# Masking of repeated token ids in late sorted tiles, with a longer tile-table build, in a gated cross-attention plus routed-expert kernel

A Trainium2 kernel in raw Bass, reviewed for correctness before it was run.

## The reference

~~~python
import numpy as np
import jax
import jax.numpy as jnp
def _softmax(x, axis=-1):
    return jax.nn.softmax(x, axis=axis)
def _gelu(x):
    return jax.nn.gelu(x, approximate=True)
def _silu(x):
    return jax.nn.silu(x)
def _sigmoid(x):
    return jax.nn.sigmoid(x)
def _layernorm(x, axis=-1, eps=1e-05):
    m = jnp.mean(x, axis=axis, keepdims=True)
    v = jnp.var(x, axis=axis, keepdims=True)
    return (x - m) / jnp.sqrt(v + eps)
def _scatter_add(tgt, idx, src, axis=0):
    return tgt.at[idx].add(src)
def _segment_sum(src, seg, n):
    return jax.ops.segment_sum(src, seg, n)
kernel_name = 'mk_flamingo_gated_d1_seqx_r8_543a25'
def setup_inputs(seed: int=0):
    np.random.seed(seed)
    _w = jnp.asarray
    def _rec_inputs():
        import jax
        import jax.numpy as jnp
        _rk = jax.random.key(seed)
        x = 7.22e-05 + 1 * jax.random.normal(jax.random.fold_in(_rk, 1), (128, 64, 128), jnp.float32)
        _lenS = 64 - jax.random.randint(jax.random.fold_in(_rk, 7), (128,), 0, max(1, 64 // 4) + 1, jnp.int32)
        _lenS2 = 64 - jax.random.randint(jax.random.fold_in(_rk, 8), (128,), 0, max(1, 64 // 4) + 1, jnp.int32)
        _ctx_1024P = jax.random.normal(jax.random.fold_in(_rk, 11), (128, 16, 128), jnp.float32)
        _ctx_1024c = jax.random.dirichlet(jax.random.fold_in(_rk, 511), 0.3 * jnp.ones((16,), jnp.float32), (128, 64))
        _ctx_1024t = jnp.einsum('bsk,bkd->bsd', _ctx_1024c, _ctx_1024P)
        _ctx_1024t = _ctx_1024t * jax.lax.rsqrt(jnp.mean(jnp.square(_ctx_1024t)) + 1e-12) * 0.953939
        ctx_1024 = 4.13588e-05 + 0.999923 * (_ctx_1024t + 0.3 * jax.random.normal(jax.random.fold_in(_rk, 611), (128, 64, 128), jnp.float32))
        _validS = jnp.arange(64)[None, :] < _lenS[:, None]
        _validS2 = jnp.arange(64)[None, :] < _lenS2[:, None]
        _causal = jnp.tril(jnp.ones((64, 64), dtype=bool))
        mask_BxSxS2_bk1 = jnp.broadcast_to(_validS2[:, None, :], (128, 64, 64))
        _g = jax.random.normal(jax.random.fold_in(_rk, 9001), (2, 1), jnp.float32)
        _g = jnp.sign(_g) * jnp.maximum(jnp.abs(_g), 1.0) + (_g == 0) * 1.0
        g_xattn = _g[0]
        g_ffn = _g[1]
        return (x, ctx_1024, mask_BxSxS2_bk1, g_xattn, g_ffn)
    x, ctx_1024, mask_BxSxS2_bk1, g_xattn, g_ffn = _rec_inputs()
    def _L0_xattn_setup():
        import jax, jax.numpy as jnp
        import numpy as np
        DIM_IN, DIM_Q, DIM_V = (128, 128, 128)
        B, S = (4, 256)
        NEG_INF = 1000000000.0
        key = jax.random.key(seed)
        ks = jax.random.split(key, 11)
        c_q = (6.0 / (DIM_IN + DIM_Q)) ** 0.5
        c_v = (6.0 / (DIM_IN + DIM_V)) ** 0.5
        b_bound = 1.0 / np.sqrt(DIM_IN)
        return {'query': jax.random.normal(ks[0], (B, S, DIM_IN), jnp.float32), 'key': jax.random.normal(ks[1], (B, S, DIM_IN), jnp.float32), 'value': jax.random.normal(ks[2], (B, S, DIM_IN), jnp.float32), 'mask': jax.random.randint(ks[3], (B, S, S), 0, 2).astype(bool), 'Wq': jax.random.uniform(ks[4], (DIM_Q, DIM_IN), jnp.float32, -c_q, c_q), 'bq': jax.random.uniform(ks[5], (DIM_Q,), jnp.float32, -b_bound, b_bound), 'Wk': jax.random.uniform(ks[6], (DIM_Q, DIM_IN), jnp.float32, -c_q, c_q), 'bk': jax.random.uniform(ks[7], (DIM_Q,), jnp.float32, -b_bound, b_bound), 'Wv': jax.random.uniform(ks[8], (DIM_V, DIM_IN), jnp.float32, -c_v, c_v), 'bv': jax.random.uniform(ks[9], (DIM_V,), jnp.float32, -b_bound, b_bound)}
    _L0_xattn_all = _L0_xattn_setup()
    _L0_xattn_in = {k: v for k, v in _L0_xattn_all.items() if k in ('Wq', 'bq', 'Wk', 'bk', 'Wv', 'bv')}
    del _L0_xattn_all
    def _L0_ffn_setup():
        import jax, jax.numpy as jnp
        import numpy as np
        NUM_EXPERTS = 8
        TOP_K = 2
        ROUTE_SCALE = 1.0
        DIM = 128
        HID = 128
        B, S = (2, 512)
        key = jax.random.key(seed)
        ks = jax.random.split(key, 9)
        sc = 0.05
        return {'x': jax.random.normal(ks[0], (B, S, DIM), dtype=jnp.float32), 'gate_w': jax.random.normal(ks[1], (NUM_EXPERTS, DIM), dtype=jnp.float32) * sc, 'w1': jax.random.normal(ks[2], (NUM_EXPERTS, HID, DIM), dtype=jnp.float32) * sc, 'w2': jax.random.normal(ks[3], (NUM_EXPERTS, DIM, HID), dtype=jnp.float32) * sc, 'w3': jax.random.normal(ks[4], (NUM_EXPERTS, HID, DIM), dtype=jnp.float32) * sc, 'sw1': jax.random.normal(ks[5], (HID, DIM), dtype=jnp.float32) * sc, 'sw2': jax.random.normal(ks[6], (DIM, HID), dtype=jnp.float32) * sc, 'sw3': jax.random.normal(ks[7], (HID, DIM), dtype=jnp.float32) * sc, 'expert_bias': jnp.zeros((NUM_EXPERTS,), dtype=jnp.float32)}
    _L0_ffn_all = _L0_ffn_setup()
    _L0_ffn_in = {k: v for k, v in _L0_ffn_all.items() if k in ('gate_w', 'w1', 'w2', 'w3', 'sw1', 'sw2', 'sw3', 'expert_bias')}
    del _L0_ffn_all
    return {'x': x, 'ctx_1024': ctx_1024, 'mask_BxSxS2_bk1': mask_BxSxS2_bk1, 'g_xattn': g_xattn, 'g_ffn': g_ffn, 'L0_xattn_Wq': _L0_xattn_in['Wq'], 'L0_xattn_bq': _L0_xattn_in['bq'], 'L0_xattn_Wk': _L0_xattn_in['Wk'], 'L0_xattn_bk': _L0_xattn_in['bk'], 'L0_xattn_Wv': _L0_xattn_in['Wv'], 'L0_xattn_bv': _L0_xattn_in['bv'], 'L0_ffn_gate_w': _L0_ffn_in['gate_w'], 'L0_ffn_w1': _L0_ffn_in['w1'], 'L0_ffn_w2': _L0_ffn_in['w2'], 'L0_ffn_w3': _L0_ffn_in['w3'], 'L0_ffn_sw1': _L0_ffn_in['sw1'], 'L0_ffn_sw2': _L0_ffn_in['sw2'], 'L0_ffn_sw3': _L0_ffn_in['sw3'], 'L0_ffn_expert_bias': _L0_ffn_in['expert_bias']}
def reference(x, ctx_1024, mask_BxSxS2_bk1, g_xattn, g_ffn, L0_xattn_Wq, L0_xattn_bq, L0_xattn_Wk, L0_xattn_bk, L0_xattn_Wv, L0_xattn_bv, L0_ffn_gate_w, L0_ffn_w1, L0_ffn_w2, L0_ffn_w3, L0_ffn_sw1, L0_ffn_sw2, L0_ffn_sw3, L0_ffn_expert_bias):
    import jax
    import jax.numpy as jnp
    def _L0_xattn_ref(query, key, value, mask, Wq, bq, Wk, bk, Wv, bv):
        import jax, jax.numpy as jnp
        import numpy as np
        DIM_IN, DIM_Q, DIM_V = (128, 128, 128)
        B, S = (4, 256)
        NEG_INF = 1000000000.0
        q = jnp.einsum('bsd,qd->bsq', query, Wq) + bq
        k = jnp.einsum('bsd,qd->bsq', key, Wk) + bk
        v = jnp.einsum('bsd,vd->bsv', value, Wv) + bv
        scale = 1.0 / jnp.sqrt(jnp.asarray(q.shape[-1], q.dtype))
        scores = jnp.einsum('bqd,bkd->bqk', q, k) * scale
        scores = jnp.where(mask, -NEG_INF, scores)
        affinity = jax.nn.softmax(scores, axis=-1)
        out = jnp.einsum('bqk,bkv->bqv', affinity, v)
        return out
    def _L0_ffn_ref(x, gate_w, w1, w2, w3, sw1, sw2, sw3, expert_bias):
        import jax, jax.numpy as jnp
        import numpy as np
        NUM_EXPERTS = 8
        TOP_K = 2
        ROUTE_SCALE = 1.0
        DIM = 128
        HID = 128
        B, S = (2, 512)
        bs, slen, dim = x.shape
        xf = x.reshape(-1, dim)
        scores = jax.nn.sigmoid((xf @ gate_w.T).astype(jnp.float32))
        _, sel = jax.lax.top_k(scores + expert_bias[None, :], TOP_K)
        top_scores = jnp.take_along_axis(scores, sel, axis=1) * ROUTE_SCALE
        flat_sel = sel.reshape(-1)
        order = jnp.argsort(flat_sel, stable=True)
        scores_sorted = top_scores.reshape(-1)[order]
        tok_idx = order // TOP_K
        expert_ids = flat_sel[order]
        routed = xf[tok_idx]
        routed = (routed.astype(jnp.float32) * scores_sorted[:, None]).astype(x.dtype)
        out_r = jnp.zeros_like(routed)
        for e in range(NUM_EXPERTS):
            m = (expert_ids == e)[:, None]
            h = jax.nn.silu(routed @ w1[e].T) * (routed @ w3[e].T)
            out_r = out_r + jnp.where(m, h @ w2[e].T, jnp.zeros((), routed.dtype))
        shared = jax.nn.silu(xf @ sw1.T) * (xf @ sw3.T) @ sw2.T
        out_r = (out_r.astype(jnp.float32) * scores_sorted[:, None]).astype(x.dtype)
        out = shared.at[tok_idx].add(out_r)
        return out.reshape(bs, slen, dim)
    x = x + jnp.tanh(g_xattn[0]) * _L0_xattn_ref(_layernorm(x, axis=-1), ctx_1024, ctx_1024, mask_BxSxS2_bk1, L0_xattn_Wq, L0_xattn_bq, L0_xattn_Wk, L0_xattn_bk, L0_xattn_Wv, L0_xattn_bv)
    x = x + jnp.tanh(g_ffn[0]) * _L0_ffn_ref(_layernorm(x, axis=-1), L0_ffn_gate_w, L0_ffn_w1, L0_ffn_w2, L0_ffn_w3, L0_ffn_sw1, L0_ffn_sw2, L0_ffn_sw3, L0_ffn_expert_bias)
    return x
_drawn_inputs = setup_inputs
def setup_inputs(seed=0):
    import zlib
    import numpy as np
    out = dict(_drawn_inputs(seed))
    spreads = {'L0_ffn_expert_bias': (0.0, 0.345)}
    factors = {'L0_xattn_bq': 5.395, 'L0_xattn_bk': 64.0, 'L0_ffn_gate_w': 3.495}
    for name, (base, spread) in spreads.items():
        noise = np.random.default_rng([zlib.crc32(name.encode()), seed]).standard_normal(out[name].shape)
        drawn = base * np.exp(spread * noise) if base else spread * noise
        out[name] = jnp.asarray(drawn.astype(out[name].dtype))
    for name, factor in factors.items():
        out[name] = (out[name] * factor).astype(out[name].dtype)
    return out
~~~

## The kernel before

This version failed with a data race:

~~~text
RaceCondition: Single-core race (core 0)
WRITE(out) without proper synchronization with prior op WRITE(out) that updates sent1 to 80, but this WRITE only waited on sent1 >= 64. Both are SDMA packets (numbered per (queue, engine) ring, over the whole run, in the order their producers registered them): prior is packet #84 on SWDGE queue 0 (qPoolDynamic) engine 14; current is packet #85 on SWDGE queue 0 (qPoolDynamic) engine 0: different SDMA engines of one queue, and nothing but a waited semaphore orders packets across engines. Remedy: wait the earlier DMA's semaphore before issuing the later one, or keep every packet of one destinatio [cut]
Prior Instruction I-11643 :  PL DMACopy out=[dt.float32@out_set:[[128, 8192], [1, 128]]] in=[dt.float32@y_sb_set+512:[[2048, 128], [1, 128]], dt.uint32@got_set+1316:[[4224, 128], [1, 1]], R[Pool_val_8191_11641]] queue=qPoolDynamic mode=Copy oob_is_err=False cce_op=AluOpType.bypass single_packet=False ant_dge_precooked=False  update:S[sent1]+=16
Current Instruction I-11647 :  PL DMACopy out=[dt.float32@out_set:[[128, 8192], [1, 128]]] in=[dt.float32@y_sb_set+640:[[2048, 128], [1, 128]], dt.uint32@got_set+1580:[[4224, 128], [1, 1]], R[Pool_val_8191_11645]] queue=qPoolDynamic mode=Copy oob_is_err=False cce_op=AluOpType.bypass single_packet=False ant_dge_precooked=False  update:S[sent1]+=16
~~~

Parts that the change does not touch are left out, as marked.

~~~python
from contextlib import ExitStack
import numpy as np
import concourse.bass as bass
from concourse import mybir
F32 = mybir.dt.float32
F32R = mybir.dt.float32r
U8 = mybir.dt.uint8
U32 = mybir.dt.uint32
I32 = mybir.dt.int32
ALU = mybir.AluOpType
ACT = mybir.ActivationFunctionType
X = mybir.AxisListType.X
P = 128
BATCHES, SEQ, DIM = 128, 64, 128
EXPERTS, TOP_K = 8, 2
TOKENS = BATCHES * SEQ
TILE = P
TILES = 4
GROUP = TILES * TILE
GROUPS = TOKENS // GROUP
ALL_TILES = GROUPS * TILES
PAIR = TILE // SEQ
EPS = 1e-5
SCALE = float(np.float32(1.0) / np.sqrt(np.float32(DIM)))
MASKED = -1e9
FAR = -3e38
PAIRS = EXPERTS * (EXPERTS - 1) // 2
REGION = TOKENS
RECORD = 264
X_AT, S_AT, Q_AT, ID_AT = DIM, 2 * DIM, 2 * DIM + 2, 2 * DIM + 4
SLOTS = 4
SORTED = TOKENS // TILE + PAIRS - 1
QUADS = -(-SORTED // 4)
EARLY_GROUPS = 12
EARLY = (EARLY_GROUPS * GROUP - PAIRS * (TILE - 1)) // TILE // 4 * 4
PARTS = ((0, EARLY), (EARLY, 4 * QUADS))
TABLE_OPS = 14
NOWHERE = TOKENS
ROUND = float(2 ** 23 * TILE)
WCOLS = 3 * DIM
SHARED_COLS = 3 * DIM + EXPERTS
STEPS = GROUPS + 7
NORM_STEPS = GROUPS + 5
BATCH = 2
ROUTES = [(10 - 2 + 2 * b, 10 - 1 + 2 * b, 10 + 2 * b) for b in range(5)] + [(18, 18, 19), (20, 20, 21), (22, None, None)]
COUNT_STEP = 20
N = TILES * BATCH
ROUTE_OPS = 28
COUNTED, ROUTED = 23, 28
# ... lines 50 to 60 left out
SCATTERS, LAST_SCATTERS = scatter_plan()
def norms_by(s):
    return TILES * (min(s + 1, GROUPS) + max(0, min(s - 4, GROUPS)))
def in_quad(q):
    return min(4, SORTED - 4 * q)
def slot_count(q):
    return sum(in_quad(k) for k in range(q % SLOTS, q + 1, SLOTS))
def build(nc, x, ctx_t, mask, w_qk, w_v, b_qk, bv_row, bias_row, gates, w_exp, w_sh, out):
    stack = ExitStack()
    with stack:
        def sb(name, shape, dt=F32):
            return stack.enter_context(nc.sbuf_tensor(name, shape, dt))
        def sem(name):
            return stack.enter_context(nc.semaphore(name))
# ... lines 75 to 77 left out
        scratch = nc.dram_tensor("scratch", (PAIRS * REGION + TILE, RECORD), F32, kind="Internal").ap()
# ... lines 79 to 91 left out
        minus = sb("minus", [P, P])
        ones_r, minus_r = sb("ones_r", [P, P], F32R), sb("minus_r", [P, P], F32R)
        restart = sb("restart", [P, PAIRS * N])
        own_half, gate_own = sb("own_half", [P, PAIR]), sb("gate_own", [P, PAIR])
        neg_half = sb("neg_half", [P, 2 * TILES])
        counts_i, counts_f = sb("counts_i", [P, 80], I32), sb("counts_f", [P, 80])
        desc, cat_id, cat_low, rank_of, steps_of = (counts_f[:, 0:8], counts_f[:, 8:36], counts_f[:, 36:64],
                                                    counts_f[:, 64:65], counts_f[:, 65:71])
        first_of = sb("first_of", [P, 6])
        blank = sb("blank", [P, RECORD])
        masked = sb("masked", [P, TILES, SEQ])
        mask_sb = sb("mask_sb", [P, ALL_TILES, SEQ], U8)
        ctx_in = ring("ctx_in", 4, [GROUP])
        stats, moments = ring("stats", 2, [2 * TILES, 6]), ring("moments", 2, [2 * TILES, 2])
        var_eps, rstd, nbias = ring("var_eps", 2, [2 * TILES]), ring("rstd", 2, [2 * TILES]), ring("nbias", 2, [2 * TILES])
        normed, nT = ring("normed", 2, [TILES, DIM]), ring("nT", 2, [GROUP])
        kT, vals = ring("kT", 2, [GROUP]), ring("vals", 3, [TILES, DIM])
        probs, diag, diagT = ring("probs", 2, [TILES, SEQ]), ring("diag", 2, [TILES, TILE]), ring("diagT", 2, [TILES, TILE])
        neg_max, row_sum, row_inv = ring("neg_max", 2, [TILES]), ring("row_sum", 2, [TILES]), ring("row_inv", 2, [TILES])
# ... lines 111 to 115 left out
        cat = sb("cat", [P, N])
        cat_hot, so_far = ring("cat_hot", 2, [PAIRS * N], F32R), ring("so_far", 2, [PAIRS * N], F32R)
        taken = sb("taken", [P, PAIRS * N])
        place = sb("place", [P, N])
        running = sb("running", [P, PAIRS], F32R)
        spot = sb("spot", [P, ALL_TILES], U32)
        first_le, facts = sb("first_le", [P, PAIRS, 6]), sb("facts", [P, 5, PAIRS])
        whole, tiles_of, ends, early_tiles = (sb(n, [P, PAIRS]) for n in ("whole", "tiles_of", "ends", "early_tiles"))
        le, own_cat, own_facts = sb("le", [P, PAIRS + 1]), sb("own_cat", [P, PAIRS]), sb("own_facts", [P, 5, PAIRS])
        mine, at_full, t_row = sb("mine", [P, 5]), sb("at_full", [P, 1]), sb("t_row", [P, 1])
        row_tab, w_tab = sb("row_tab", [1, 4 * QUADS], I32), sb("w_tab", [1, 4 * QUADS, 2], I32)
        sh_th, sh_act, sh_T = sb("sh_th", [P, GROUP]), sb("sh_act", [P, GROUP]), ring("sh_T", 2, [GROUP])
        got = ring("got", SLOTS, [4, RECORD])
        gT = ring("gT", 3, [TILE])
        act, hid, hT = ring("act", 3, [2, DIM]), ring("hid", 3, [2, DIM]), ring("hT", 3, [2, TILE])
        y_sb = ring("y_sb", SLOTS, [4, DIM])
        banks = [stack.enter_context(nc.psum_tensor(f"bank{i}", [P, GROUP], F32)) for i in range(8)]
        nT_bank, k_bank, v_bank, s_bank, dT_bank, at_bank, n2_bank, side_bank = banks
        gate_ps = n2_bank[:, :TILES * EXPERTS]
        up_banks, gate_banks = (k_bank, s_bank), (v_bank, dT_bank)
        hT_bank, y_bank, gT_bank = nT_bank, at_bank, n2_bank
        count_banks = (nT_bank, side_bank)
        x_in = [sem(f"x_in{g}") for g in range(GROUPS)]
        ctx_come = [sem(f"ctx_come{i}") for i in range(4)]
        small_in, mask_in, w_in, wsh_in, qk_in, v_in, gates_in = (
            sem(n) for n in ("small_in", "mask_in", "w_in", "wsh_in", "qk_in", "v_in", "gates_in"))
        ident_made, half_made, own_made, fill_made, ones_made, tri_made, iota_made, ids_made, blank_made, heads_blank, restart_made = (
            sem(n) for n in ("ident_made", "half_made", "own_made", "fill_made", "ones_made", "tri_made", "iota_made",
                             "ids_made", "blank_made", "heads_blank", "restart_made"))
        tanh_g, gate_own_made, wsh2_made, wq_made, fold_done, fold_made, split_made, count_made = (
            sem(n) for n in ("tanh_g", "gate_own_made", "wsh2_made", "wq_made", "fold_done", "fold_made", "split_made",
                             "count_made"))
        stats_made, moments_made, eps_added, rstd_made, nbias_made, normed_made, rec_made = (
            sem(n) for n in ("stats_made", "moments_made", "eps_added", "rstd_made", "nbias_made", "normed_made", "rec_made"))
        negated = sem("negated")
        nT_done, nT_made, k_done, v_done, k_made, v_made = (
            sem(n) for n in ("nT_done", "nT_made", "k_done", "v_done", "k_made", "v_made"))
        scores_done, scores_made, max_made, exp_made, inv_made, scale_made, diag_made = (
# ... lines 154 to 156 left out
        nT2_done, nT2_made, gates_done, th_made, route_made, pos_done = (
            sem(n) for n in ("nT2_done", "nT2_made", "gates_done", "th_made", "route_made", "pos_done"))
        recs_stored = [sem(f"recs_stored{k}") for k in range(2)]
        counts_done, facts_made, early_made, tabs_done, table_made = (
            sem(n) for n in ("counts_done", "facts_made", "early_made", "tabs_done", "table_made"))
        sh_up_done, sh_gate_done, sh_th_made, sh_act_made, sh_T_made, sh_down_done, sh_out_made = (
            sem(n) for n in ("sh_up_done", "sh_gate_done", "sh_th_made", "sh_act_made", "sh_T_made", "sh_down_done", "sh_out_made"))
        got_in = [sem(f"got_in{i}") for i in range(SLOTS)]
        sent = [sem(f"sent{i}") for i in range(SLOTS)]
        gT_done, gT_made, up_done, gate_done, act_made, hid_made, hT_done, hT_made, y_done, y_made = (
            sem(n) for n in ("gT_done", "gT_made", "up_done", "gate_done", "act_made", "hid_made", "hT_done", "hT_made",
                             "y_done", "y_made"))
        row_of = lambda g: rec[:, TILES * g:TILES * (g + 1), X_AT:X_AT + DIM]
        x_tiles = x.rearrange("(t p) d -> p t d", p=P)
        by_tile = lambda ap: ap[:, :].rearrange("p (t d) -> p t d", t=TILES)
        tile_at = lambda t: slice(t * TILE, (t + 1) * TILE)
        def sync(sp):
            def load_x(g):
                sp.dma_start(row_of(g), x_tiles[:, TILES * g:TILES * (g + 1), :]).then_inc(x_in[g], 16)
            def load_ctx(g):
                if g >= 4:
                    sp.wait_ge(k_done, g - 3)
                    sp.wait_ge(v_done, g - 3)
                sp.dma_start(ctx_in[g % 4], ctx_t[:, g * GROUP:(g + 1) * GROUP]).then_inc(ctx_come[g % 4], 16)
            regs = [sp.alloc_register(f"row{j}") for j in range(4)]
            def gather(q):
                if q >= SLOTS:
                    sp.wait_ge(sent[q % SLOTS], 16 * slot_count(q - SLOTS))
                sp.load(regs, row_tab[0:1, 4 * q:4 * q + 4])
                at = [sp.snap(r, min_val=0, max_val=PAIRS * REGION) for r in regs]
                for j in range(in_quad(q)):
                    sp.dma_start(got[q % SLOTS][:, j, :], scratch[bass.ds(at[j], TILE), :]).then_inc(got_in[q % SLOTS], 16)
            load_x(0)
            sp.dma_start(wqk[:, :], w_qk).then_inc(qk_in, 16)
            sp.dma_start(bqk[:, :], b_qk).then_inc(small_in, 16)
            sp.dma_start(bv[:, :], bv_row.to_broadcast([2, DIM])).then_inc(small_in, 16)
            load_ctx(0)
            sp.dma_start(wv[:, :], w_v).then_inc(v_in, 16)
            sp.dma_start(gate_in[:, :], gates.to_broadcast([P, 2])).then_inc(gates_in, 16)
            sp.dma_start(bias_all[:, :], bias_row.to_broadcast([P, EXPERTS])).then_inc(small_in, 16)
            load_x(1)
            load_ctx(1)
            sp.dma_start(mask_sb[:, :, :], mask).then_inc(mask_in, 16)
            sp.dma_start(wsh[:, :], w_sh).then_inc(wsh_in, 16)
            for g in range(2, GROUPS):
                load_x(g)
                load_ctx(g)
                if g == 3:
                    sp.wait_ge(blank_made, 2)
                    sp.dma_start(heads[:TILE], blank[:, :].unsqueeze(1).to_broadcast([P, PAIRS, RECORD])).then_inc(heads_blank, 16)
                    sp.dma_start(scratch[PAIRS * REGION:], blank[:, :]).then_inc(heads_blank, 16)
                if g == 4:
                    sp.dma_start(w[:, :, :], w_exp).then_inc(w_in, 16)
            for k, (lo, hi) in enumerate(PARTS):
                sp.wait_ge(table_made, TABLE_OPS * (k + 1))
                sp.wait_ge(recs_stored[k], 16 * TILES * (EARLY_GROUPS, GROUPS - EARLY_GROUPS)[k])
                for q in range(lo // 4, hi // 4):
                    gather(q)
            for q in range(QUADS - SLOTS, QUADS):
                sp.wait_ge(sent[q % SLOTS], 16 * slot_count(q))
        def tensor(pe):
            def attend(g):
                pe.wait_ge(diagT_made, g + 1)
                pe.wait_ge(v_made, g + 1)
# ... lines 221 to 224 left out
                for t in range(TILES):
                    done = pe.matmul(at_bank[:, tile_at(t)], diagT[g % 2][:, t, :], vals[g % 3][:, t, :], start=True, stop=True)
                done.then_inc(attn_done, 1)
            def turn_normed(g):
                pe.wait_ge(normed_made, TILES * (g + 1))
                if g:
                    pe.wait_ge(nT_made, g)
                for t in range(TILES):
                    done = pe.transpose(nT_bank[:, tile_at(t)], normed[g % 2][:, t, :], ident[:, :])
                done.then_inc(nT_done, 1)
            def make_scores(g):
                pe.wait_ge(nT_made, g + 1)
# ... lines 237 to 273 left out
            def turn_again(g):
# ... lines 275 to 277 left out
                for t in range(TILES):
                    done = pe.transpose(n2_bank[:, tile_at(t)], rec[:, TILES * g + t, :DIM], ident[:, :])
                done.then_inc(nT2_done, 1)
            def make_gates(g):
                pe.wait_ge(nT2_made, g + 1)
                if g == 0:
                    pe.wait_ge(wsh_in, 16)
                for t in range(TILES):
                    done = pe.matmul(gate_ps[:, t * EXPERTS:(t + 1) * EXPERTS], nT2[g % 2][:, tile_at(t)], wsh[:, 3 * DIM:],
                                     start=True, stop=True)
                done.then_inc(gates_done, 1)
            def find_places(b):
                by_cat = lambda ap: ap[:, :N * PAIRS].rearrange("p (c t) -> p c t", t=N)
# ... lines 291 to 296 left out
                if b:
                    done = pe.matmul(at, ones_r[:, :], running[:, :].unsqueeze(2).to_broadcast([P, PAIRS, N]), start=False, stop=True)
                done.then_inc(pos_done, 1)
            def count_records(k):
                pe.wait_ge(route_made, ROUTE_OPS * (EARLY_GROUPS // BATCH, len(ROUTES))[k])
                if k == 0:
                    pe.wait_ge(nT_made, GROUPS)
                pe.matmul(count_banks[k][:, 0:PAIRS], ones[:, :], running[:, :].bitcast(F32), start=True, stop=True).then_inc(counts_done, 1)
            def lay_table(k):
                n = PARTS[k][1] - PARTS[k][0]
                pe.wait_ge(table_made, TABLE_OPS * k + 12)
                for j, column in enumerate((t_row[:, :], mine[:, 2:3], mine[:, 3:4])):
                    done = pe.matmul(count_banks[k][0:1, 64 + j * n:64 + (j + 1) * n], column, ident[:, :n], start=True, stop=True)
                done.then_inc(tabs_done, 1)
            def shared_up(g):
                pe.wait_ge(nT2_made, g + 1)
                pe.wait_ge(k_made, min(g + 6, GROUPS))
                if g:
                    pe.wait_ge(sh_act_made, g)
                pe.matmul(up_banks[0][:, :], wsh[:, 0:DIM], nT2[g % 2], start=True, stop=True).then_inc(sh_up_done, 1)
            def shared_gate(g):
                pe.wait_ge(v_made, min(g + 6, GROUPS))
                if g:
                    pe.wait_ge(sh_T_made, g)
                pe.matmul(gate_banks[0][:, :], wsh[:, DIM:2 * DIM], nT2[g % 2], start=True, stop=True).then_inc(sh_gate_done, 1)
            def shared_down(g):
                pe.wait_ge(sh_T_made, g + 1)
# ... lines 324 to 328 left out
                for t in range(TILES):
                    done = pe.matmul(at_bank[:, tile_at(t)], sh_T[g % 2][:, tile_at(t)], wsh2[:, :], start=True, stop=True)
                done.then_inc(sh_down_done, 1)
            regs = [[pe.alloc_register(f"expert{k}_{j}") for j in range(4)] for k in range(2)]
            experts = {}
# ... lines 334 to 338 left out
            def turn_sorted(i):
                q = i // 4
                if i % 4 == 0:
                    pe.wait_ge(got_in[q % SLOTS], 16 * slot_count(q))
                pe.wait_ge(*(gT_made, i) if i else (th_made, GROUPS))
                pe.transpose(gT_bank[:, :TILE], got[q % SLOTS][:, i % 4, :DIM], ident[:, :]).then_inc(gT_done, 1)
            def layer1(i):
# ... lines 346 to 370 left out
            pe.matmul(at_bank[:, 0:DIM], wqk[:, DIM:], wq_c[:, :], start=True, stop=True)
            pe.matmul(at_bank[:, DIM:DIM + 1], wq_c[:, :], bqk[:, 1:2], start=True, stop=True).then_inc(fold_done, 1)
            pe.wait_ge(ident_made, 2)
            for s in range(STEPS):
                if 4 <= s < GROUPS + 4:
# ... lines 376 to 392 left out
                    make_gates(s - 6)
                    shared_gate(s - 6)
                for b, (_, _, placed_at) in enumerate(ROUTES):
                    if placed_at == s:
                        find_places(b)
                if s == COUNT_STEP:
                    count_records(0)
                if s == COUNT_STEP + 1:
                    lay_table(0)
            pe.wait_ge(table_made, TABLE_OPS)
            pe.wait_ge(w_in, 16)
            turn_sorted(0)
            turn_sorted(1)
            for i in range(SORTED + 2):
                if i == EARLY:
                    pe.wait_ge(table_made, 2 * TABLE_OPS)
                if i < SORTED:
                    if i % 2 == 0:
                        load_experts(i)
                    layer1(i)
                if i + 2 < SORTED:
                    turn_sorted(i + 2)
                if 1 <= i <= SORTED:
                    turn_hidden(i - 1)
                if i >= 2:
# ... lines 418 to 424 left out
        def scalar(ac):
# ... lines 426 to 439 left out
            def copy_sorted(i):
                ac.wait_ge(gT_done, i + 1)
                if i >= 3:
                    ac.wait_ge(gate_done, 2 * (i - 2))
# ... lines 444 to 516 left out
        def vector(dve):
# ... lines 518 to 602 left out
            def count_pairs(b):
# ... lines 604 to 609 left out
                dve.tensor_tensor(by_cat(cat_hot[b % 2]), cat_low.unsqueeze(2).to_broadcast(full),
                                  cat[:, :].unsqueeze(1).to_broadcast(full), ALU.is_equal).then_inc(route_made, 1)
                dve.wait_ge(route_made, past + 22)
                if b == 0:
                    dve.wait_ge(restart_made, 2)
                dve.tensor_tensor_scan(so_far[b % 2][:, :], restart[:, :], cat_hot[b % 2].bitcast(F32)[:, :], 0.0,
                                       ALU.mult, ALU.add).then_inc(route_made, 1)
            def place_tokens(b):
# ... lines 618 to 624 left out
                else:
                    dve.tensor_copy(running[:, :], last).then_inc(route_made, 1)
                dve.wait_ge(route_made, past + 24)
                dve.reduce_sum(place[:, :], taken[:, :].rearrange("p (c t) -> p t c", t=N), X).then_inc(route_made, 1)
                dve.wait_ge(route_made, past + 26)
                dve.scalar_tensor_tensor(place[:, :], cat[:, :], float(REGION), place[:, :], ALU.mult, ALU.add).then_inc(route_made, 1)
                dve.wait_ge(route_made, past + 27)
                dve.tensor_scalar(spot[:, N * b:N * (b + 1)], place[:, :], float((PAIRS - 1) * REGION), None, ALU.add).then_inc(route_made, 1)
            def count_tiles(k):
                count, past = count_banks[k][:, 0:PAIRS], TABLE_OPS * k
                up = (TILE - 1) / 2 if k else -(TILE - 1) / 2
                dve.wait_ge(counts_done, k + 1)
                dve.tensor_scalar(whole[:, :], count, up, ROUND, ALU.add, ALU.add).then_inc(table_made, 1)
                dve.tensor_scalar(facts[:, 0, :], count, float(-TILE), 0.0, ALU.add, ALU.max).then_inc(table_made, 1)
                dve.wait_ge(table_made, past + 1)
                dve.tensor_scalar(whole[:, :], whole[:, :], -ROUND, 1.0 / TILE, ALU.add, ALU.mult).then_inc(table_made, 1)
                dve.wait_ge(table_made, past + 3)
                if k:
                    dve.wait_ge(early_made, 3)
                    dve.tensor_tensor(tiles_of[:, :], whole[:, :], early_tiles[:, :], ALU.subtract).then_inc(table_made, 1)
                else:
                    dve.tensor_copy(tiles_of[:, :], whole[:, :]).then_inc(table_made, 1)
                dve.wait_ge(table_made, past + 4)
                dve.tensor_tensor_scan(ends[:, :], ones[:, :PAIRS], tiles_of[:, :], 0.0, ALU.mult, ALU.add).then_inc(table_made, 1)
                dve.wait_ge(table_made, past + 5)
                dve.tensor_tensor(facts[:, 4, :], ends[:, :], whole[:, :], ALU.subtract).then_inc(table_made, 1)
                dve.tensor_scalar(le[:, 1:], ends[:, :], rank_of, None, ALU.is_le).then_inc(table_made, 1)
            def describe_tiles(k):
                past, full = TABLE_OPS * k, [P, 5, PAIRS]
                dve.wait_ge(facts_made, 8)
                dve.wait_ge(table_made, past + 7)
                dve.tensor_tensor(own_cat[:, :], le[:, :PAIRS], le[:, 1:], ALU.subtract).then_inc(table_made, 1)
                dve.wait_ge(table_made, past + 8)
                dve.tensor_tensor(own_facts[:, :, :], facts[:, :, :], own_cat[:, :].unsqueeze(1).to_broadcast(full), ALU.mult).then_inc(table_made, 1)
                dve.wait_ge(table_made, past + 9)
                if k:
                    dve.wait_ge(tabs_done, 1)
                dve.reduce_sum(mine[:, :], own_facts[:, :, :], X).then_inc(table_made, 1)
                dve.wait_ge(table_made, past + 10)
                dve.tensor_scalar(at_full[:, :], mine[:, 4:5], rank_of, float(-TILE), ALU.subtract, ALU.mult).then_inc(table_made, 1)
                dve.wait_ge(table_made, past + 11)
                dve.scalar_tensor_tensor(t_row[:, :], at_full[:, :], mine[:, 0:1], mine[:, 1:2], ALU.min, ALU.add).then_inc(table_made, 1)
            def write_table(k):
                (lo, hi), n = PARTS[k], PARTS[k][1] - PARTS[k][0]
                at = lambda j, m: count_banks[k][0:1, 64 + j * n:64 + (j + m) * n]
                dve.wait_ge(tabs_done, k + 1)
                dve.tensor_scalar(row_tab[:, lo:hi], at(0, 1), float(PAIRS * REGION), None, ALU.add).then_inc(table_made, 1)
                dve.tensor_copy(w_tab[:, lo:hi, :], at(1, 2).rearrange("o (e t) -> o t e", e=2)).then_inc(table_made, 1)
            def note_early():
                dve.wait_ge(table_made, 6)
                dve.tensor_scalar(early_tiles[:, :], facts[:, 4, :], -1.0, float(EARLY), ALU.mult, ALU.add).then_inc(early_made, 1)
                dve.wait_ge(early_made, 1)
                dve.tensor_scalar(early_tiles[:, :], early_tiles[:, :], 0.0, None, ALU.max).then_inc(early_made, 1)
                dve.wait_ge(early_made, 2)
                dve.tensor_tensor(early_tiles[:, :], early_tiles[:, :], whole[:, :], ALU.min).then_inc(early_made, 1)
            def note_categories():
                full = [P, PAIRS, 6]
                first, second = facts[:, 2, :], facts[:, 3, :]
# ... lines 683 to 685 left out
                dve.tensor_scalar(facts[:, 1, :], cat_id, float(REGION), float(-PAIRS * REGION), ALU.mult, ALU.add).then_inc(facts_made, 1)
                dve.tensor_copy(le[:, 0:1], ones[:, 0:1]).then_inc(facts_made, 1)
                dve.wait_ge(facts_made, 3)
                dve.reduce_sum(first, first_le[:, :, :], X).then_inc(facts_made, 1)
# ... lines 690 to 695 left out
                dve.wait_ge(facts_made, 7)
                dve.tensor_scalar(second, second, 1.0, None, ALU.add).then_inc(facts_made, 1)
            def shared_hidden(g):
                dve.wait_ge(sh_th_made, g + 1)
                dve.scalar_tensor_tensor(sh_act[:, :], sh_th[:, :], 1.0, up_banks[0][:, :], ALU.add, ALU.mult).then_inc(sh_act_made, 1)
                dve.wait_ge(sh_act_made, g + 1)
                dve.wait_ge(sh_gate_done, g + 1)
                if g >= 2:
                    dve.wait_ge(sh_down_done, g - 1)
                dve.tensor_tensor(sh_T[g % 2], sh_act[:, :], gate_banks[0][:, :], ALU.mult).then_inc(sh_T_made, 1)
            def shared_result(g):
                dve.wait_ge(sh_down_done, g + 1)
                dve.wait_ge(rec_made, TILES * (g + 1))
                dve.tensor_tensor(row_of(g), row_of(g), by_tile(at_bank), ALU.add).then_inc(sh_out_made, 1)
            def copy_result(i):
                q = i // 4
                dve.wait_ge(y_done, i + 1)
                if i % 4 == 0 and q >= SLOTS:
                    dve.wait_ge(sent[q % SLOTS], 16 * slot_count(q - SLOTS))
                dve.tensor_tensor(y_sb[q % SLOTS][:, i % 4, :], y_bank[:, :DIM], got[q % SLOTS][:, i % 4, X_AT:X_AT + DIM], ALU.add).then_inc(y_made, 1)
            dve.wait_ge(qk_in, 16)
            dve.reduce_sum(wq_sum[:, :], wqk[:, :DIM], X).then_inc(wq_made, 1)
            dve.wait_ge(small_in, 48)
            dve.wait_ge(wq_made, 1)
            dve.tensor_tensor(wq_shift[:, 0:1], bqk[:, 0:1], wq_sum[:, :], ALU.subtract).then_inc(wq_made, 1)
            dve.wait_ge(wq_made, 2)
            dve.tensor_scalar(wq_shift[:, 1:2], wq_shift[:, 0:1], 1.0 / DIM, None, ALU.mult).then_inc(wq_made, 1)
            dve.wait_ge(wq_made, 3)
            dve.tensor_scalar(wq_c[:, :], wqk[:, :DIM], wq_shift[:, 1:2], None, ALU.add).then_inc(wq_made, 1)
            for s in range(STEPS):
                if 3 <= s < GROUPS + 3:
                    if s == 3:
                        dve.wait_ge(tanh_g, 1)
                        dve.wait_ge(own_made, 3)
                        dve.tensor_scalar(gate_own[:, :], own_half[:, :], gate_t[:, 0:1], None, ALU.mult).then_inc(gate_own_made, 1)
                        dve.wait_ge(gate_own_made, 1)
                    row_scales(s - 3)
# ... lines 733 to 740 left out
                if s == 0:
                    dve.wait_ge(ones_made, 1)
                    dve.wait_ge(tri_made, 2)
                    dve.tensor_copy(ones_r[:, :], ones[:, :]).then_inc(split_made, 1)
                    dve.tensor_copy(minus_r[:, :], minus[:, :]).then_inc(split_made, 1)
                    dve.wait_ge(iota_made, 6)
                    dve.wait_ge(small_in, 48)
                    dve.tensor_copy(bv_hi[:, :], bv[:, :]).then_inc(split_made, 1)
# ... lines 749 to 769 left out
                    if placed_at == s:
                        place_tokens(b)
                    if ranked_at == s:
                        rank_experts(b)
                    if weighed_at == s:
                        weigh_pair(b)
                        count_pairs(b)
            for i in range(SORTED + 2):
                if i < SORTED:
                    for e in range(2):
                        dve.wait_ge(act_made, 2 * i + e + 1)
                        dve.wait_ge(gate_done, 2 * (i + 1))
                        if i >= 3:
                            dve.wait_ge(hT_done, i - 2)
                        dve.scalar_tensor_tensor(hid[i % 3][:, e, :], gate_banks[i % 2][:, tile_at(e)],
                                                 got[i // 4 % SLOTS][:, i % 4, Q_AT + e:Q_AT + e + 1], act[i % 3][:, e, :],
                                                 ALU.mult, ALU.mult).then_inc(hid_made, 1)
                if i >= 2:
                    copy_result(i - 2)
# ... lines 789 to 800 left out
        def gpsimd(pool):
            def norm_rstd(s):
# ... lines 803 to 807 left out
                if s >= 7:
                    pool.wait_ge(rec_made, TILES * (s - 6))
                pool.tensor_scalar(var_eps[i][:, at], moments[i][:, at, 1], EPS, None, ALU.add).then_inc(eps_added, 1)
                pool.tensor_scalar(nbias[i][:, at], moments[i][:, at, 0], -1.0, None, ALU.mult).then_inc(negated, 1)
                pool.wait_ge(eps_added, s + 1)
                pool.tensor_tensor(rstd[i][:, at], var_eps[i][:, at], neg_half[:, at], ALU.pow).then_inc(rstd_made, 1)
# ... lines 814 to 823 left out
            def send_record(b, t):
# ... lines 825 to 828 left out
                pool.indirect_dma_start(scratch, bass.IndirectOffsetOnAxis(spot[:, t:t + 1], 0), rec[:, t, :], None,
                                        bounds_check=PAIRS * REGION - 1, oob_is_err=False).then_inc(recs_stored[t >= TILES * EARLY_GROUPS], 16)
            pool.memset(ident[:, :], 0.0).then_inc(ident_made, 1)
            pool.wait_ge(ident_made, 1)
            pool.affine_select(out=ident[:, :], in_=ident[:, :], compare_op=ALU.not_equal, fill=1.0, base=0, pattern=[[-1, P]],
                               channel_multiplier=1).then_inc(ident_made, 1)
            pool.memset(neg_half[:, :], -0.5).then_inc(half_made, 1)
            pool.memset(ones[:, :], 1.0).then_inc(ones_made, 1)
            pool.memset(minus[:, :], -1.0).then_inc(tri_made, 1)
            pool.memset(own_half[:, :], 1.0).then_inc(own_made, 1)
            pool.wait_ge(own_made, 1)
            for b, (base, step) in enumerate(((SEQ - 1, -1), (-SEQ, 1))):
                pool.affine_select(out=own_half[:, b:b + 1], in_=own_half[:, b:b + 1], compare_op=ALU.is_ge, fill=0.0, base=base,
                                   pattern=[[0, 1]], channel_multiplier=step).then_inc(own_made, 1)
            pool.memset(masked[:, :, :], MASKED).then_inc(fill_made, 1)
            pool.wait_ge(half_made, 1)
            norm_rstd(0)
            pool.wait_ge(ones_made, 1)
            pool.wait_ge(tri_made, 1)
            pool.affine_select(out=minus[:, :], in_=minus[:, :], compare_op=ALU.is_ge, fill=0.0, base=0, pattern=[[-1, P]],
                               channel_multiplier=1).then_inc(tri_made, 1)
            pool.iota(counts_i[:, 0:8], [[-1, EXPERTS]], base=EXPERTS, channel_multiplier=0).then_inc(iota_made, 1)
            pool.iota(counts_i[:, 8:36], [[1, PAIRS]], base=0, channel_multiplier=0).then_inc(iota_made, 1)
            pool.iota(counts_i[:, 36:64], [[1, PAIRS]], base=1 - PAIRS, channel_multiplier=0).then_inc(iota_made, 1)
            pool.iota(counts_i[:, 64:65], [[1, 1]], base=0, channel_multiplier=1).then_inc(iota_made, 1)
            pool.iota(counts_i[:, 65:71], [[1, 6]], base=1, channel_multiplier=0).then_inc(iota_made, 1)
            pool.iota(counts_i[:, 71:72], [[1, 1]], base=0, channel_multiplier=-1).then_inc(iota_made, 1)
            pool.memset(rec[:, :, ID_AT:], 0.0).then_inc(ids_made, 1)
            pool.memset(restart[:, :], 1.0).then_inc(restart_made, 1)
            pool.wait_ge(restart_made, 1)
            pool.memset(restart[:, :].rearrange("p (c t) -> p c t", t=N)[:, :, 0], 0.0).then_inc(restart_made, 1)
            pool.memset(blank[:, :], 0.0).then_inc(blank_made, 1)
            pool.wait_ge(blank_made, 1)
            pool.iota(blank[:, ID_AT:ID_AT + 1].bitcast(U32), [[0, 1]], base=NOWHERE, channel_multiplier=0).then_inc(blank_made, 1)
            pool.wait_ge(ids_made, 1)
            pool.iota(rec[:, :, ID_AT].bitcast(U32), [[TILE, ALL_TILES]], base=0, channel_multiplier=1).then_inc(ids_made, 1)
            pool.wait_ge(ids_made, 2)
            pool.wait_ge(blank_made, 2)
            for s in range(STEPS):
                if 3 <= s < GROUPS + 3:
                    spread_probs(s - 3)
                for b, t in SCATTERS[s][0]:
                    send_record(b, t)
                if 1 <= s < NORM_STEPS:
# ... lines 873 to 875 left out
                    pool.wait_ge(wsh_in, 16)
                    pool.tensor_scalar(wsh2[:, :], wsh[:, 2 * DIM:3 * DIM], gate_t[:, 1:2], 0.5, ALU.mult, ALU.mult).then_inc(wsh2_made, 1)
                for b, t in SCATTERS[s][1]:
                    send_record(b, t)
            for b, t in LAST_SCATTERS:
                send_record(b, t)
            for i in range(SORTED):
                q = i // 4
                pool.wait_ge(y_made, i + 1)
                pool.indirect_dma_start(out, bass.IndirectOffsetOnAxis(got[q % SLOTS][:, i % 4, ID_AT:ID_AT + 1].bitcast(U32), 0),
                                        y_sb[q % SLOTS][:, i % 4, :], None, bounds_check=TOKENS - 1,
                                        oob_is_err=False).then_inc(sent[q % SLOTS], 16)
        block = stack.enter_context(nc.Block())
        block.sync(sync)
        block.tensor(tensor)
        block.vector(vector)
        block.scalar(scalar)
        block.gpsimd(gpsimd)
def kernel(**inputs):
# ... lines 895 to 914 left out
    aps = [nc.dram_tensor(k, v.shape, mybir.dt.from_np(v.dtype), kind="ExternalInput").ap() for k, v in arrays.items()]
    out = nc.dram_tensor("out", (TOKENS, DIM), F32, kind="ExternalOutput").ap()
# ... lines 917 to 920 left out
~~~

## The change

The last tile of a category is shifted back so that it ends on the category's last record, which makes it repeat rows of the tile before it. The change computes, for each late tile, how many leading rows are repeats (`low`), spreads that over all partitions with one more matmul, and compares it with the partition number to get the mask `pad`. After each late quad is gathered, `fix_ids` overwrites the ids of the repeated rows with `NOWHERE`, so the bounds check drops them. Each output row is then written by one scatter only, and the scatters need no ordering among themselves.

~~~diff
--- before.py
+++ after.py
@@ -33,9 +33,9 @@
 QUADS = -(-SORTED // 4)
 EARLY_GROUPS = 12
 EARLY = (EARLY_GROUPS * GROUP - PAIRS * (TILE - 1)) // TILE // 4 * 4
 PARTS = ((0, EARLY), (EARLY, 4 * QUADS))
-TABLE_OPS = 14
+TABLE_OPS = (0, 14, 14 + 17)
 NOWHERE = TOKENS
 ROUND = float(2 ** 23 * TILE)
 WCOLS = 3 * DIM
 SHARED_COLS = 3 * DIM + EXPERTS
@@ -97,8 +97,9 @@
         counts_i, counts_f = sb("counts_i", [P, 80], I32), sb("counts_f", [P, 80])
         desc, cat_id, cat_low, rank_of, steps_of = (counts_f[:, 0:8], counts_f[:, 8:36], counts_f[:, 36:64],
                                                     counts_f[:, 64:65], counts_f[:, 65:71])
         first_of = sb("first_of", [P, 6])
+        nowhere = sb("nowhere", [P, 4], U32)
         blank = sb("blank", [P, RECORD])
         masked = sb("masked", [P, TILES, SEQ])
         mask_sb = sb("mask_sb", [P, ALL_TILES, SEQ], U8)
         ctx_in = ring("ctx_in", 4, [GROUP])
@@ -121,9 +122,10 @@
         spot = sb("spot", [P, ALL_TILES], U32)
         first_le, facts = sb("first_le", [P, PAIRS, 6]), sb("facts", [P, 5, PAIRS])
         whole, tiles_of, ends, early_tiles = (sb(n, [P, PAIRS]) for n in ("whole", "tiles_of", "ends", "early_tiles"))
         le, own_cat, own_facts = sb("le", [P, PAIRS + 1]), sb("own_cat", [P, PAIRS]), sb("own_facts", [P, 5, PAIRS])
-        mine, at_full, t_row = sb("mine", [P, 5]), sb("at_full", [P, 1]), sb("t_row", [P, 1])
+        mine, at_full, t_row, low = sb("mine", [P, 5]), sb("at_full", [P, 1]), sb("t_row", [P, 1]), sb("low", [P, 1])
+        low_bc, pad = sb("low_bc", [P, P]), sb("pad", [P, 4 * QUADS], U8)
         row_tab, w_tab = sb("row_tab", [1, 4 * QUADS], I32), sb("w_tab", [1, 4 * QUADS, 2], I32)
         sh_th, sh_act, sh_T = sb("sh_th", [P, GROUP]), sb("sh_act", [P, GROUP]), ring("sh_T", 2, [GROUP])
         got = ring("got", SLOTS, [4, RECORD])
         gT = ring("gT", 3, [TILE])
@@ -138,11 +140,11 @@
         x_in = [sem(f"x_in{g}") for g in range(GROUPS)]
         ctx_come = [sem(f"ctx_come{i}") for i in range(4)]
         small_in, mask_in, w_in, wsh_in, qk_in, v_in, gates_in = (
             sem(n) for n in ("small_in", "mask_in", "w_in", "wsh_in", "qk_in", "v_in", "gates_in"))
-        ident_made, half_made, own_made, fill_made, ones_made, tri_made, iota_made, ids_made, blank_made, heads_blank, restart_made = (
+        ident_made, half_made, own_made, fill_made, ones_made, tri_made, iota_made, ids_made, nowhere_made, blank_made, heads_blank, restart_made = (
             sem(n) for n in ("ident_made", "half_made", "own_made", "fill_made", "ones_made", "tri_made", "iota_made",
-                             "ids_made", "blank_made", "heads_blank", "restart_made"))
+                             "ids_made", "nowhere_made", "blank_made", "heads_blank", "restart_made"))
         tanh_g, gate_own_made, wsh2_made, wq_made, fold_done, fold_made, split_made, count_made = (
             sem(n) for n in ("tanh_g", "gate_own_made", "wsh2_made", "wq_made", "fold_done", "fold_made", "split_made",
                              "count_made"))
         stats_made, moments_made, eps_added, rstd_made, nbias_made, normed_made, rec_made = (
@@ -162,10 +164,10 @@
         sh_up_done, sh_gate_done, sh_th_made, sh_act_made, sh_T_made, sh_down_done, sh_out_made = (
             sem(n) for n in ("sh_up_done", "sh_gate_done", "sh_th_made", "sh_act_made", "sh_T_made", "sh_down_done", "sh_out_made"))
         got_in = [sem(f"got_in{i}") for i in range(SLOTS)]
         sent = [sem(f"sent{i}") for i in range(SLOTS)]
-        gT_done, gT_made, up_done, gate_done, act_made, hid_made, hT_done, hT_made, y_done, y_made = (
-            sem(n) for n in ("gT_done", "gT_made", "up_done", "gate_done", "act_made", "hid_made", "hT_done", "hT_made",
+        ids_fixed, gT_done, gT_made, up_done, gate_done, act_made, hid_made, hT_done, hT_made, y_done, y_made = (
+            sem(n) for n in ("ids_fixed", "gT_done", "gT_made", "up_done", "gate_done", "act_made", "hid_made", "hT_done", "hT_made",
                              "y_done", "y_made"))
         row_of = lambda g: rec[:, TILES * g:TILES * (g + 1), X_AT:X_AT + DIM]
         x_tiles = x.rearrange("(t p) d -> p t d", p=P)
         by_tile = lambda ap: ap[:, :].rearrange("p (t d) -> p t d", t=TILES)
@@ -207,9 +209,9 @@
                     sp.dma_start(scratch[PAIRS * REGION:], blank[:, :]).then_inc(heads_blank, 16)
                 if g == 4:
                     sp.dma_start(w[:, :, :], w_exp).then_inc(w_in, 16)
             for k, (lo, hi) in enumerate(PARTS):
-                sp.wait_ge(table_made, TABLE_OPS * (k + 1))
+                sp.wait_ge(table_made, TABLE_OPS[k + 1])
                 sp.wait_ge(recs_stored[k], 16 * TILES * (EARLY_GROUPS, GROUPS - EARLY_GROUPS)[k])
                 for q in range(lo // 4, hi // 4):
                     gather(q)
             for q in range(QUADS - SLOTS, QUADS):
@@ -303,11 +305,14 @@
                     pe.wait_ge(nT_made, GROUPS)
                 pe.matmul(count_banks[k][:, 0:PAIRS], ones[:, :], running[:, :].bitcast(F32), start=True, stop=True).then_inc(counts_done, 1)
             def lay_table(k):
                 n = PARTS[k][1] - PARTS[k][0]
-                pe.wait_ge(table_made, TABLE_OPS * k + 12)
+                pe.wait_ge(table_made, TABLE_OPS[k] + 12)
                 for j, column in enumerate((t_row[:, :], mine[:, 2:3], mine[:, 3:4])):
                     done = pe.matmul(count_banks[k][0:1, 64 + j * n:64 + (j + 1) * n], column, ident[:, :n], start=True, stop=True)
+                if k:
+                    pe.wait_ge(table_made, TABLE_OPS[k] + 14)
+                    done = pe.matmul(count_banks[k][:, 64 + 3 * n:64 + 4 * n], low_bc[:, :], ident[:, :n], start=True, stop=True)
                 done.then_inc(tabs_done, 1)
             def shared_up(g):
                 pe.wait_ge(nT2_made, g + 1)
                 pe.wait_ge(k_made, min(g + 6, GROUPS))
@@ -398,15 +403,15 @@
                 if s == COUNT_STEP:
                     count_records(0)
                 if s == COUNT_STEP + 1:
                     lay_table(0)
-            pe.wait_ge(table_made, TABLE_OPS)
+            pe.wait_ge(table_made, TABLE_OPS[1])
             pe.wait_ge(w_in, 16)
             turn_sorted(0)
             turn_sorted(1)
             for i in range(SORTED + 2):
                 if i == EARLY:
-                    pe.wait_ge(table_made, 2 * TABLE_OPS)
+                    pe.wait_ge(table_made, TABLE_OPS[2])
                 if i < SORTED:
                     if i % 2 == 0:
                         load_experts(i)
                     layer1(i)
@@ -630,9 +635,9 @@
                 dve.scalar_tensor_tensor(place[:, :], cat[:, :], float(REGION), place[:, :], ALU.mult, ALU.add).then_inc(route_made, 1)
                 dve.wait_ge(route_made, past + 27)
                 dve.tensor_scalar(spot[:, N * b:N * (b + 1)], place[:, :], float((PAIRS - 1) * REGION), None, ALU.add).then_inc(route_made, 1)
             def count_tiles(k):
-                count, past = count_banks[k][:, 0:PAIRS], TABLE_OPS * k
+                count, past = count_banks[k][:, 0:PAIRS], TABLE_OPS[k]
                 up = (TILE - 1) / 2 if k else -(TILE - 1) / 2
                 dve.wait_ge(counts_done, k + 1)
                 dve.tensor_scalar(whole[:, :], count, up, ROUND, ALU.add, ALU.add).then_inc(table_made, 1)
                 dve.tensor_scalar(facts[:, 0, :], count, float(-TILE), 0.0, ALU.add, ALU.max).then_inc(table_made, 1)
@@ -649,9 +654,9 @@
                 dve.wait_ge(table_made, past + 5)
                 dve.tensor_tensor(facts[:, 4, :], ends[:, :], whole[:, :], ALU.subtract).then_inc(table_made, 1)
                 dve.tensor_scalar(le[:, 1:], ends[:, :], rank_of, None, ALU.is_le).then_inc(table_made, 1)
             def describe_tiles(k):
-                past, full = TABLE_OPS * k, [P, 5, PAIRS]
+                past, full = TABLE_OPS[k], [P, 5, PAIRS]
                 dve.wait_ge(facts_made, 8)
                 dve.wait_ge(table_made, past + 7)
                 dve.tensor_tensor(own_cat[:, :], le[:, :PAIRS], le[:, 1:], ALU.subtract).then_inc(table_made, 1)
                 dve.wait_ge(table_made, past + 8)
@@ -663,14 +668,21 @@
                 dve.wait_ge(table_made, past + 10)
                 dve.tensor_scalar(at_full[:, :], mine[:, 4:5], rank_of, float(-TILE), ALU.subtract, ALU.mult).then_inc(table_made, 1)
                 dve.wait_ge(table_made, past + 11)
                 dve.scalar_tensor_tensor(t_row[:, :], at_full[:, :], mine[:, 0:1], mine[:, 1:2], ALU.min, ALU.add).then_inc(table_made, 1)
+                if k:
+                    dve.tensor_scalar(low[:, :], at_full[:, :], mine[:, 0:1], 0.0, ALU.subtract, ALU.max).then_inc(table_made, 1)
+                    dve.wait_ge(table_made, past + 13)
+                    dve.tensor_scalar(low_bc[:, :], ones[:, :], low[:, :], None, ALU.mult).then_inc(table_made, 1)
             def write_table(k):
                 (lo, hi), n = PARTS[k], PARTS[k][1] - PARTS[k][0]
                 at = lambda j, m: count_banks[k][0:1, 64 + j * n:64 + (j + m) * n]
                 dve.wait_ge(tabs_done, k + 1)
                 dve.tensor_scalar(row_tab[:, lo:hi], at(0, 1), float(PAIRS * REGION), None, ALU.add).then_inc(table_made, 1)
                 dve.tensor_copy(w_tab[:, lo:hi, :], at(1, 2).rearrange("o (e t) -> o t e", e=2)).then_inc(table_made, 1)
+                if k:
+                    at = count_banks[k][:, 64 + 3 * n:64 + 4 * n]
+                    dve.tensor_scalar(pad[:, lo:hi], at, rank_of, None, ALU.is_gt).then_inc(table_made, 1)
             def note_early():
                 dve.wait_ge(table_made, 6)
                 dve.tensor_scalar(early_tiles[:, :], facts[:, 4, :], -1.0, float(EARLY), ALU.mult, ALU.add).then_inc(early_made, 1)
                 dve.wait_ge(early_made, 1)
@@ -706,8 +718,12 @@
             def shared_result(g):
                 dve.wait_ge(sh_down_done, g + 1)
                 dve.wait_ge(rec_made, TILES * (g + 1))
                 dve.tensor_tensor(row_of(g), row_of(g), by_tile(at_bank), ALU.add).then_inc(sh_out_made, 1)
+            def fix_ids(q):
+                n = in_quad(q)
+                dve.wait_ge(got_in[q % SLOTS], 16 * slot_count(q))
+                dve.copy_predicated(got[q % SLOTS][:, :n, ID_AT].bitcast(U32), pad[:, 4 * q:4 * q + n], nowhere[:, :n]).then_inc(ids_fixed, 1)
             def copy_result(i):
                 q = i // 4
                 dve.wait_ge(y_done, i + 1)
                 if i % 4 == 0 and q >= SLOTS:
@@ -775,8 +791,13 @@
                         weigh_pair(b)
                         count_pairs(b)
             for i in range(SORTED + 2):
                 if i < SORTED:
+                    if i % 4 == 0 and i >= EARLY:
+                        if i == EARLY:
+                            dve.wait_ge(nowhere_made, 1)
+                            dve.wait_ge(table_made, TABLE_OPS[2])
+                        fix_ids(i // 4)
                     for e in range(2):
                         dve.wait_ge(act_made, 2 * i + e + 1)
                         dve.wait_ge(gate_done, 2 * (i + 1))
                         if i >= 3:
@@ -859,8 +880,9 @@
             pool.memset(restart[:, :].rearrange("p (c t) -> p c t", t=N)[:, :, 0], 0.0).then_inc(restart_made, 1)
             pool.memset(blank[:, :], 0.0).then_inc(blank_made, 1)
             pool.wait_ge(blank_made, 1)
             pool.iota(blank[:, ID_AT:ID_AT + 1].bitcast(U32), [[0, 1]], base=NOWHERE, channel_multiplier=0).then_inc(blank_made, 1)
+            pool.iota(nowhere[:, :], [[0, 4]], base=NOWHERE, channel_multiplier=0).then_inc(nowhere_made, 1)
             pool.wait_ge(ids_made, 1)
             pool.iota(rec[:, :, ID_AT].bitcast(U32), [[TILE, ALL_TILES]], base=0, channel_multiplier=1).then_inc(ids_made, 1)
             pool.wait_ge(ids_made, 2)
             pool.wait_ge(blank_made, 2)
@@ -881,8 +903,10 @@
                 send_record(b, t)
             for i in range(SORTED):
                 q = i // 4
                 pool.wait_ge(y_made, i + 1)
+                if i >= EARLY:
+                    pool.wait_ge(ids_fixed, q + 1 - EARLY // 4)
                 pool.indirect_dma_start(out, bass.IndirectOffsetOnAxis(got[q % SLOTS][:, i % 4, ID_AT:ID_AT + 1].bitcast(U32), 0),
                                         y_sb[q % SLOTS][:, i % 4, :], None, bounds_check=TOKENS - 1,
                                         oob_is_err=False).then_inc(sent[q % SLOTS], 16)
         block = stack.enter_context(nc.Block())
~~~

## The check

The check is the build for the chip, then a run in the instruction-level simulator with its race detector on. The run must end, and the outputs must be finite and agree with the reference within bounds. The ways it can end:

A. it passes
B. a data race: two accesses to the same memory (SBUF, PSUM or DRAM) that nothing orders, a PSUM bank conflict among them
C. a semaphore race: a wait that different increments can meet, or an increment or clear that is not ordered with a wait and can change what the wait sees
D. deadlock or hang: instructions wait on each other for ever, whether the build finds the cycle, the simulator stops, or the run times out
E. NaN or inf turns up in an output or on the way
F. wrong values: finite, but they differ from the reference by more than the check allows
G. a read of memory that was never written or still holds another tile's data, or an access out of bounds
H. the build refuses the kernel: no space, an operand or instruction that the hardware rules do not allow, or a check of the builder such as low-precision accumulation
I. the chip stops the program with an error

## The review, before the run

**Table counts.** For k=1, `count_tiles` gives 7 increments. `describe_tiles` gives 5 plus `low` and `low_bc`, which makes 14. `write_table` gives 3, which makes 17. `TABLE_OPS = (0, 14, 31)` matches, and so do the PE waits at 14+12 and 14+14. `low` runs after the `past + 11` wait, so `at_full` and `mine` are ready. Safe.

**PSUM.** n = 92-20 = 72, so the new matmul fills columns 280:352 of `side_bank`, within 512. It is a single start/stop group. By the PSUM page, `first_mm` clears bits and not data, so the three earlier rows survive. VectorE reads only after `tabs_done` reaches 2, now raised by the last matmul. Safe.

**Mask layout.** `low_bc.T @ ident[:, :n]` puts low[j] in column j on every partition, and `rank_of` is the partition number. Columns 20..91 of `pad` are written, and `fix_ids` reads 20..90. Safe.

**got slots.** `fix_ids(q)` waits for the full `got_in` count and touches only column `ID_AT`. PE and the other VectorE reads use other columns. The scatter waits `ids_fixed >= q + 1 - 5`, and quads 5..22 raise it in order. The next gather waits `sent`, which follows that scatter. No race or cycle found.

**VectorE wait at i == EARLY.** The engine waits on its own `table_made`. `turn_sorted(20)` already blocked PE at i=18 on the late gather. The late table must therefore precede this point in VectorE order. Safe.

**Dtypes.** Ids up to 8192 are exact. A U32 bitcast of a strided column is already used on `rec`. The operand forms of `copy_predicated` are not visible elsewhere, so a small build risk stays.

**Repeats.** With integer tile counts, `low = max(at_full - max(count-128, 0), 0)` is exactly the overlap. Unused ranks have zero facts and are masked. This closes the reported race.

**Least trusted: the tile counts that feed `at_full` and `low`.** For k=0, `whole` is floor(count/128), formed as `(count - 63.5) + ROUND` with `ROUND` = 2^30. The fp32 spacing is 128 above 2^30 but 64 below it. For count = 0 the sum 2^30 - 63.5 rounds to 2^30 - 64, so `whole` becomes -0.5. Every early count of 31 or less does this; from 32 up it rounds to 0.

`note_early` clamps with `max(…, 0.0)` first and then takes `ALU.min` with `whole`, so `early_tiles` stays -0.5. In the late part `tiles_of = whole - early_tiles` is then ceil + 0.5.

Take a category with 10 early and 14 total records, with integer start s:
- `ends` = s+1.5 and `facts[:, 4]` = s+0.5.
- Rank s gets `at_full` = -64, so it gathers 64 rows from the unfilled tail of the preceding region. Only each region's first 128 rows are blanked.

Let the next category have 300 records and no early tile:
- It starts at s+1.5 and owns ranks s+2..s+4, with `at_full` 64, 192, 320 and row starts 64, 172, 172.
- `low` is 0, 20, 148, so the third tile is masked whole.
- Its rows 0..63 are in no tile, and 64 rows of `out` are never written.

Are such categories likely? Logits have a spread near 2 and pass through a sigmoid. The biases have a spread of 0.345, so about 1.0 between the extreme experts. Pairs of the two lowest experts should get almost none of 6144 tokens, while 32 is only 0.5%. Very likely several of the 28 pairs fall below it.

The old run reached tile 20 without overlap. That says the first 20 tiles were probably clean, and nothing about later categories. The mask does not repair half-integer offsets.

The simulator fills unwritten memory with NaN. The unfilled scratch rows enter the expert matmuls, and unwritten `out` rows stay NaN. Their garbage ids are probably dropped by the bounds check, but the lost rows remain.

Chances: A 0.23, B 0.05, C 0.01, D 0.03, E 0.41, F 0.13, G 0.09, H 0.04, I 0.01.

Forecast: E

## The result

The version produced NaN or inf.

~~~text
NonfiniteError: scratch has 16896 nan elements, 50%
~~~

## The repair

A later version passed the same check. Against the failing version:

~~~diff
--- before.py
+++ after.py
@@ -30,19 +30,19 @@
 X_AT, S_AT, Q_AT, ID_AT = DIM, 2 * DIM, 2 * DIM + 2, 2 * DIM + 4
 SLOTS = 4
 SORTED = TOKENS // TILE + PAIRS - 1
 QUADS = -(-SORTED // 4)
 EARLY_GROUPS = 12
 EARLY = (EARLY_GROUPS * GROUP - PAIRS * (TILE - 1)) // TILE // 4 * 4
 PARTS = ((0, EARLY), (EARLY, 4 * QUADS))
 TABLE_OPS = (0, 14, 14 + 17)
 NOWHERE = TOKENS
-ROUND = float(2 ** 23 * TILE)
+ROUND = float(3 * 2 ** 22 * TILE)
 WCOLS = 3 * DIM
 SHARED_COLS = 3 * DIM + EXPERTS
 STEPS = GROUPS + 7
 NORM_STEPS = GROUPS + 5
 BATCH = 2
 ROUTES = [(10 - 2 + 2 * b, 10 - 1 + 2 * b, 10 + 2 * b) for b in range(5)] + [(18, 18, 19), (20, 20, 21), (22, None, None)]
 COUNT_STEP = 20
 N = TILES * BATCH
 ROUTE_OPS = 28
~~~

## Why

The fault is the rounding constant. The change did not touch it: the version before had it too, but that run stopped earlier, on a race.

`count_tiles` turns a record count into whole tiles with `dve.tensor_scalar(whole[:, :], count, up, ROUND, ALU.add, ALU.add)`. It then subtracts `ROUND` and multiplies by 1/128. The trick needs an fp32 spacing of 128 around `ROUND`, so that the sum snaps to a multiple of 128. `ROUND = float(2 ** 23 * TILE)` is exactly 2^30. The spacing is 128 above that value and 64 below it.

For k=1, `up` is +63.5, so every sum lies above 2^30 and the result is a correct ceiling. For k=0, `up` is -63.5, so counts up to 63 land below 2^30. A count of 0 gives 2^30 - 63.5, which rounds to 2^30 - 64. A count of 31 gives 2^30 - 32.5, which also rounds to 2^30 - 64. From 32 to 127 the sum rounds to 2^30. A category with at most 31 early records therefore gets `whole` = -0.5 instead of 0.

`note_early` keeps that value. It clamps at 0.0 first and afterwards takes `ALU.min` with `whole`, so `early_tiles` becomes -0.5. In the late part `tiles_of = whole - early_tiles` is half a tile too large.

For such a category starting at integer s, `facts[:, 4]` is s + 0.5. Rank s then gets `at_full` = (s + 0.5 - s) × -128 = -64, and `t_row` lies 64 rows before the category's region. The gather of `scratch[bass.ds(at[j], TILE), :]` reads 64 rows from the tail of the region before, plus 64 rows of its own. Each region has 8192 rows, so that tail is normally never filled.

The message fits this exactly. A gather reads 128 × 264 = 33792 elements, and 64 × 264 = 16896 is half of it. Unwritten memory is NaN in the simulator. The new `pad` does not help, because it rewrites only ids after the rows are in `got`, and `low` is 0 here.

The earlier run narrows the place. Its `sent1` reached 80 at the first scatter of quad 5, that is tile 20, and the race came at tile 21. PE waits for a whole quad's gathers, so quads 0 to 5 had been read without this error. If both runs had the same non-finite check on, the bad gather is tile 24 or later.

The repair changes one line: `ROUND = float(3 * 2 ** 22 * TILE)`, which is 1.5 × 2^30. The spacing there is 128 on both sides, so -63.5 rounds to 0 and `whole` is a true floor for every count. It is a cure. For all other counts the old and new constants give the same result. That the repaired run passes therefore shows that some category did have at most 31 early records.

The added semaphore counts, the extra matmul, `low`, `pad` and `fix_ids` stand unchanged in the passing version. They have nothing to do with the failure.

The evidence does not show which category or tile was read first, or how many categories were affected. It also does not show whether the half tiles played a part in the earlier race at tiles 20 and 21.

## On a chip

It could do harm on a chip too: VectorE computes in fp32 (the Trainium skill, "VectorE: DVE Perf Modes"), so the same half tile would arise. By the code's arithmetic, a later category could start at row 64 and leave 64 output rows unwritten, and stale ids in the unfilled scratch rows could overwrite others; neither was run.

## The review in hindsight

The review was right in cause and letter. The deciding step was "For count = 0 the sum 2^30 - 63.5 rounds to 2^30 - 64, so `whole` becomes -0.5." It worked out the fp32 spacing on both sides of `ROUND` in lines the change had left alone.

It then followed -0.5 through the clamp order in `note_early` to `at_full` = -64 and 64 unfilled rows. Those 64 rows of 264 elements are the 16896 of the message.

It also drew the right limit from the earlier run: a clean first 20 tiles "says … nothing about later categories".

One small difference remains. It expected the NaN to enter the expert matmuls and to stay in unwritten rows of `out`, while the tool already objected to the data read from `scratch`. Multiplying 64 by 264 would have given the size of that report beforehand.

## What to carry to other kernels

Where a kernel rounds by adding and subtracting a large fp32 constant, work out the spacing on both sides of it. A constant at a power of two has half the spacing below, so a negative offset can round to half a step; 1.5 times the power of two keeps one spacing around it. Try the smallest inputs, zero included, and follow the result through later min and max clamps. When a run stopped on one fault, the untouched lines that feed later trips are still unproven.
